# A change to a kernel

A Trainium2 kernel in raw Bass. Each change is traced through the code before it is run; then its result is given, and at the end why.

## The inputs

From the reference program:

~~~python
kernel_name = 'mk_recurrent_d1_jaxref_r8_4da4af'
~~~

The reference program's inputs, by name, type and shape:

~~~text
L0_attn_x: float32 [8, 512, 128]
L0_attn_Wkqv: float32 [4, 128, 384]
L0_attn_Wm1: float32 [4, 128, 256]
L0_attn_bm1: float32 [4, 256]
L0_attn_Wm2: float32 [4, 128, 128]
L0_attn_bm2: float32 [4, 128]
L0_attn_gn_g: float32 [4, 128]
L0_attn_gn_b: float32 [4, 128]
L0_attn_Wf1: float32 [4, 128, 256]
L0_attn_bf1: float32 [4, 256]
L0_attn_Wf2: float32 [4, 256, 128]
L0_attn_bf2: float32 [4, 128]
L0_attn_ln_g: float32 [4, 128]
L0_attn_ln_b: float32 [4, 128]
L0_ffn_gate_w: float32 [128, 8]
L0_ffn_w1: float32 [8, 128, 512]
L0_ffn_b1: float32 [8, 512]
L0_ffn_w2: float32 [8, 512, 128]
L0_ffn_b2: float32 [8, 128]
~~~

## The kernel

This version passes the check below. Parts that the changes do not touch are left out, as marked.

~~~python
import concourse.bass as bass
from concourse import mybir
from contextlib import ExitStack
def retention_moe_kernel(nc, x, Wkqv, Wm1, bm1, Wm2, bm2, gn_g, gn_b, Wf1, bf1, Wf2, bf2, ln_g, ln_b,
                         gate_w, w1, b1, w2, b2, row_floor, out):
    f32 = mybir.dt.float32
    f32r = mybir.dt.float32r
    i32 = mybir.dt.int32
    u32 = mybir.dt.uint32
    ALU = mybir.AluOpType
    ACT = mybir.ActivationFunctionType
    AX = mybir.AxisListType.X
    B, S, D = x.shape
    L = Wkqv.shape[0]
    E, FF = w1.shape[0], w1.shape[2]
    P = 128
    C = S // P
    KF = FF // P
    NT = B * C
    TOK = B * S
    SLOT_TILES = (TOK + E * (P - 1)) // P
# ... lines 22 to 25 left out
    TILES = SLOT_TILES
    TURNS = TILES + TILE_LAG
    RING = 5
    assert D == P and KF == C and B == 2 * L and TILES == 39
    x_slots = nc.dram_tensor("x_slots", [TILES * P, ROW], f32, kind="Internal").ap()
    y_rows = nc.dram_tensor("y_rows", [TOK + TILES * P, D], f32, kind="Internal").ap()
    ctx = ExitStack()
    with ctx:
        def sb(name, shape, dt=f32):
            return ctx.enter_context(nc.sbuf_tensor(name, shape, dt))
        def sem(name):
            return ctx.enter_context(nc.semaphore(name))
        pair = ctx.enter_context(nc.psum_tensor("pair", [P, 2, 512], f32))
        bank = {k: ctx.enter_context(nc.psum_tensor(f"bank{k}", [P, 512], f32)) for k in range(2, 8)}
        x_sb = sb("x_sb", [P, NT, D])
        xn = sb("xn", [P, NT, ROW])
        htok = sb("htok", [P, NT, H1])
        hT = sb("hT", [P, B, S])
# ... lines 44 to 49 left out
        all_f1 = sb("all_f1", [P, L, 2 * D])
# ... lines 51 to 57 left out
        ident = sb("ident", [P, P])
        causal = sb("causal", [P, P])
        before = sb("before", [P, P])
        ones = sb("ones", [P, 2 * P])
# ... lines 62 to 65 left out
        q_sb = sb("q_sb", [P, S])
        A_sb = sb("A_sb", [P, C, P])
        S_sb = sb("S_sb", [P, C - 1, H1])
        u_sb = sb("u_sb", [P, C, D])
        uT_h = sb("uT_h", [P, S], f32r)
        uT_l = sb("uT_l", [P, S], f32r)
        y_h = sb("y_h", [P, S], f32r)
        y_l = sb("y_l", [P, S], f32r)
        gg_sb = sb("gg_sb", [P, S])
        th_sb = sb("th_sb", [P, S])
        y_sb = sb("y_sb", [P, S])
        G_sb = sb("G_sb", [P, 2, S])
        zhat = sb("zhat", [P, 2, C, D])
        rs1 = sb("rs1", [P, C])
        rs2 = sb("rs2", [P, C])
        rs3 = sb("rs3", [P, C])
        ln_st = sb("ln_st", [P, 2, C, 6])
        ln_mv = sb("ln_mv", [P, 2, C, 2])
# ... lines 84 to 100 left out
        gn_bi = sb("gn_bi", [P, 1])
# ... lines 102 to 112 left out
        fill_info = sb("fill_info", [P, TILES, 2])
# ... lines 114 to 127 left out
        tile_at = sb("tile_at", [P, TILES])
# ... lines 129 to 135 left out
        r_te = sb("r_te", [P, TILES, E])
        tile_ef = sb("tile_ef", [P, TILES])
        tile_e = sb("tile_e", [P, TILES], i32)
        xt = [sb(f"xt{i}", [P, D]) for i in range(RING)]
        yt = [sb(f"yt{i}", [P, D]) for i in range(RING)]
        slot_info = sb("slot_info", [P, TILES, 2])
# ... lines 142 to 144 left out
        y_tok = moe_w1[:, :, :].rearrange("p e f -> p (e f)")[:, 0:B * S].rearrange("p (b s) -> p b s", b=B)
# ... lines 146 to 166 left out
        pe_g, pe_a, pe_w2, pe_gn, pe_f1 = sem("pe_g"), sem("pe_a"), sem("pe_w2"), sem("pe_gn"), sem("pe_f1")
# ... lines 168 to 172 left out
        gn_chain, gn_var, gn_rstd, gn_affine = sem("gn_chain"), sem("gn_var"), sem("gn_rstd"), sem("gn_affine")
        gn_done, y_done, G_done = sem("gn_done"), sem("y_done"), sem("G_done")
        z_half, part_made = sem("z_half"), sem("part_made")
        uT_split, y_high, y_split = sem("uT_split"), sem("y_high"), sem("y_split")
        z_done, hg_done, htok_done, hT_done = sem("z_done"), sem("hg_done"), sem("htok_done"), sem("hT_done")
        xt_in = [sem(f"xt_in{i}") for i in range(RING)]
        yt_out = [sem(f"yt_out{i}") for i in range(RING)]
        info_in, yt_weighed = sem("info_in"), sem("yt_weighed")
        w1_in = [sem(f"w1_in{i}") for i in range(RING)]
        pe_xt, xtT_done, pe_h, h_done = sem("pe_xt"), sem("xtT_done"), sem("pe_h"), sem("h_done")
# ... lines 183 to 188 stand in the diff
        def need(eng, s, v):
            if not isinstance(v, int) or v > 0:
                eng.wait_ge(s, v)
        def steps(eng, step, turns, width, lag):
# ... lines 193 to 197 left out
        def at(l, t, late, width, count):
            b, l = (t - late) % width, l + (t - late) // width
            if isinstance(l, int) and (l < 0 or l * width + b >= count):
                return None
            return l * width + b, b, l
        LB = L * B
# ... lines 204 to 207 left out
        EARLY, LATE = range(2)
        PLACES = [(s, place) for s in range(B - 1, LB) for place in (EARLY, LATE)
                  if not (place == EARLY and s in (B, B + 7, B + 14))][:TURNS]
# ... lines 211 to 216 left out
        def turned(count):
            return min(count, TILES)
        def parted(l, t):
            return turn(l, t, EARLY) is not None and l > 0
# ... lines 221 to 223 left out
            return (0, 1) if parted(l, t) else (1, 0)
        def ring(i):
            return i % RING
        def rounds(i):
# ... lines 228 to 236 stand in the diff
                sp.dma_start(x_sb[:, b * C:(b + 1) * C, :],
                             x[b].rearrange("(c p) d -> p c d", p=P)).then_inc(x_in[b], 16)
            load_x(0)
            load_x(1)
# ... lines 241 to 250 left out
            sp.dma_start(all_f1[:, :, :], Wf1.rearrange("l p f -> p l f")).then_inc(f1_in, 16)
# ... lines 252 to 260 left out
            sp.dma_start(slots[:, :, 0:H1],
                         fill.unsqueeze(1).broadcast_to([P, TILES, H1])).then_inc(filled_out, 16)
# ... lines 263 to 287 left out
            for j in range(3, TILES):
                load_tile(j)
            for q in range(RING):
                last = max(i for i in range(TILES) if ring(i) == q)
                sp.wait_ge(yt_out[q], 16 * (rounds(last) + 1))
                sp.wait_ge(w1_in[q], 16 * (rounds(last) + 1))
            for b in range(B):
                sp.dma_start(y_tok[:, b, :].rearrange("p (c d) -> p c d", c=C),
                             y_rows[b * S:(b + 1) * S, :].rearrange("(c p) d -> p c d", p=P)).then_inc(y_in[b], 16)
            for b in range(B - 1):
                sp.wait_ge(dve_out, b + 1)
                sp.dma_start(out[b].rearrange("(c p) d -> p c d", p=P),
                             y_tok[:, b, :].rearrange("p (c d) -> p c d", c=C)).then_inc(out_done, 16)
            for i in range(2):
                sp.wait_ge(dve_out, B + i)
                half = slice(i * S // 2, (i + 1) * S // 2)
                sp.dma_start(out[LAST_B, half].rearrange("(c p) d -> p c d", p=P),
                             y_tok[:, LAST_B, half].rearrange("p (c d) -> p c d", c=C // 2)).then_inc(out_done, 16)
            sp.wait_ge(out_done, 16 * (B + 1))
        @block.gpsimd
        def _(pool):
            pool.memset(ones[:, :], 1.0).then_inc(const_made, 1)
# ... lines 310 to 312 left out
            pool.affine_select(out=ident[:, :], in_=ones[:, 0:P], compare_op=ALU.is_equal, fill=0.0, base=0,
                               pattern=[[-1, P]], channel_multiplier=1).then_inc(const_made, 1)
            pool.affine_select(out=causal[:, :], in_=ones[:, 0:P], compare_op=ALU.is_ge, fill=0.0, base=0,
                               pattern=[[1, P]], channel_multiplier=-1).then_inc(const_made, 1)
            pool.affine_select(out=before[:, :], in_=ones[:, 0:P], compare_op=ALU.is_gt, fill=0.0, base=0,
# ... lines 318 to 320 left out
            pool.iota(fill_info[:, :, 0].bitcast(i32), pattern=[[P, TILES]], base=TOK, channel_multiplier=1)\
                .then_inc(fill_made, 1)
            pool.memset(xn[:, :, D:H1], 1.0).then_inc(col_made, 1)
            pool.memset(htok[:, :, D:H1], 1.0).then_inc(col_made, 1)
# ... lines 325 to 328 left out
            pool.iota(tile_at[:, :], pattern=[[1, TILES]], base=0, channel_multiplier=0,
# ... lines 330 to 343 left out
            def split(whole, high, low):
# ... lines 345 to 347 left out
                pool.tensor_tensor(low, whole, high, ALU.subtract).then_inc(part_made, 1)
# ... lines 349 to 352 left out
            def split_f1(l):
                split(all_f1[:, l, :], f1_parts[:, l, 0, :], f1_parts[:, l, 1, :])
# ... lines 355 to 370 left out
            def step(l, t):
                first = l == 0
                w = at(l, t, 3, B, LB)
                if w and w[0] != LB - 1:
                    n, b, li = w
# ... lines 376 to 379 left out
                    pool.tensor_tensor(zhat[:, b % 2, :, :], zhat[:, b % 2, :, :],
                                       all_lg[:, li, :].unsqueeze(1).broadcast_to([P, C, D]), ALU.mult)\
                        .then_inc(hg_done, 1)
                    pool.wait_ge(hg_done, n + 1)
# ... lines 384 to 389 stand in the diff
                    for k in range(1, L - 1):
                        split_f1(k)
                tile_rows(l, t, LATE)
                if w := at(l, t, 1, B, LB):
# ... lines 394 to 396 left out
                if w := at(l, t, 2, B, LB):
# ... lines 398 to 401 left out
            def tile_rows(l, t, place):
# ... lines 403 to 408 left out
                pool.wait_ge(yt_done, i + 1)
                pool.tensor_scalar(yt[ring(i)][:, :], yt[ring(i)][:, :], slot_info[:, i, 1:2], None, ALU.mult)\
# ... lines 411 to 427 left out
        def _(act):
            act.dma_start(wkqv_sb, Wkqv.rearrange("l p f -> p l f")).then_inc(kqv_in, 16)
            for b in range(B + 1):
                if b < B:
                    act.wait_ge(x_shift, b + 1)
                    for c in range(C - 1):
                        k = b * C + c
                        last = act.activation(xn[:, k, 0:D], x_sb[:, k, :], ACT.Identity, bias=x_nb[:, k:k + 1],
                                              scale=x_rs[:, k:k + 1])
                    last.then_inc(xn_done, 1)
                if b:
                    act.wait_ge(pe_xT, b)
                    act.activation(hT[:, b - 1, :], pair[:, (b - 1) % 2, :], ACT.Copy).then_inc(xT_done, 1)
                if 1 <= b <= L:
                    act.wait_ge(pe_wT, b)
                    need(act, pe_prod, b - 2)
                    act.activation(wT_sb[(b - 1) % 2], bank[2 + (b - 1) % 2][:, 0:3 * D], ACT.Copy)\
                        .then_inc(wT_done, 1)
            def tile_gelu(j):
                if j is not None and 1 <= j <= TILES:
# ... lines 448 to 450 left out
                    for k in range(KF):
                        last = act.activation(h_T[:, k * P:(k + 1) * P], bank[5][:, k * P:(k + 1) * P], ACT.Gelu,
                                              bias=w1_t[ring(i)][:, FF + k:FF + k + 1])
                    last.then_inc(h_done, 1)
            def gate(l, t):
                if w := at(l, t, 1, B, LB):
                    n, b, li = w
# ... lines 458 to 460 left out
                    act.activation(th_sb[:, :], bank[3][:, :], ACT.Tanh, bias=all_par[:, li, GATE_B:GATE_B + 1],
                                   scale=0.5).then_inc(th_done, 1)
                    act.activation(gg_sb[:, :], bank[3][:, :], ACT.Identity, bias=all_par[:, li, GATE_B:GATE_B + 1],
                                   scale=0.5).then_inc(gg_done, 1)
            def layernorm(l, t):
                if w := at(l, t, 3, B, LB):
                    n, b, _ = w
                    act.wait_ge(z_half, n + 1)
                    for c in range(C // 2, C):
                        last = act.activation(zhat[:, b % 2, c, :], bank[7][:, c * D:(c + 1) * D], ACT.Identity,
                                              bias=ln_nb[:, b % 2, c:c + 1], scale=ln_rs[:, b % 2, c:c + 1])
                    last.then_inc(z_done, 1)
            def late_turn_before(l, t):
                if turn(l, t, EARLY) is not None or l * B + t == 0:
                    return None
                return turn(l, t - 1, LATE) if t else turn(l - 1, B - 1, LATE)
            def tanh_y(b):
                act.wait_ge(y_in[b], 16)
                act.activation(th_y[:, b * C:(b + 1) * C, 0:D], y_tok[:, b, :].rearrange("p (c d) -> p c d", c=C),
                               ACT.Tanh).then_inc(e_th, 1)
            def queries(l, t):
                if w := at(l, t, 0, B, LB):
                    act.wait_ge(pe_q, w[0] + 1)
                    act.activation(q_sb[:, :], pair[:, 0, :], ACT.Copy).then_inc(q_done, 1)
            def step(l, t):
                first = l == 0
                ends = l == L
                if not first or t < 2:
                    queries(l, t)
                if parted(l, t):
                    w = at(l, t, 2, B, LB)
                    act.wait_ge(y_done, w[0] + 1)
                    act.activation(y_h[:, :], y_sb[:, :], ACT.Copy).then_inc(y_high, 1)
                if not parted(l, t):
                    gate(l, t)
                layernorm(l, t)
                tile_gelu(late_turn_before(l, t))
                if parted(l, t):
                    gate(l, t)
                if first and t == 1:
                    act.wait_ge(r_shift, 1)
                    act.activation(r_a[:, :, :], r_c[:, :, :], ACT.Exp).then_inc(r_exp, 1)
                tile_gelu(turn(l, t, EARLY))
                if w := at(l, t, 2, B, LB):
                    if w[0] == 0:
                        act.wait_ge(fb_done, 1)
                    for i, k in enumerate(halves(l, t)):
                        act.wait_ge(pe_f1, w[0] * 2 + i + 1)
                        act.activation(G_sb[:, k, :], bank[3 + k][:, :], ACT.Gelu,
                                       bias=all_par[:, w[2], F_B + k:F_B + k + 1]).then_inc(G_done, 1)
                w = at(l, t, 3, B, LB)
                if w and w[0] < LAST_LAYER:
                    n, b, li = w
                    act.wait_ge(pe_zT, n + 1)
                    act.activation(hT[:, b, :], bank[7][:, :], ACT.Identity, bias=all_par[:, li, LN_B:LN_B + 1],
                                   scale=all_par[:, li, LN_G:LN_G + 1]).then_inc(hT_done, 1)
                if l * B + t in TANH_AT:
                    if l * B + t == LB - 2:
                        act.wait_ge(scattered, 16 * NT)
                    for b in TANH_AT[l * B + t]:
                        tanh_y(b)
                if w := at(l, t, 0, B, LB):
                    act.wait_ge(pe_uT, w[0] + 1)
                    act.activation(uT_h[:, :], bank[2][:, :], ACT.Copy).then_inc(uT_done, 1)
                if first and 1 <= t < B - 1:
                    queries(l, t + 1)
                if w := at(l, t, 1, B, LB):
                    act.wait_ge(gn_affine, w[0] + 1)
                    act.activation(y_sb[:, :], bank[6][:, :], ACT.Identity, bias=gn_bi[:, :],
                                   scale=gn_sc[:, :]).then_inc(gn_done, 1)
                if turn(l + (t + 1) // B, (t + 1) % B, EARLY) is not None:
                    tile_gelu(turn(l, t, LATE))
            steps(act, step, L, B, LAG)
        @block.vector
        def _(dve):
            loaded = {}
# ... lines 537 to 540 left out
            def ln_moments(k, b):
                dve.wait_ge(ln_chain, 2 * k + 1)
                for c in range(C):
                    last = dve.bn_aggr(ln_mv[:, b % 2, c, :], ln_st[:, b % 2, c, :])
                last.then_inc(ln_chain, 1)
                dve.wait_ge(ln_chain, 2 * k + 2)
                dve.tensor_scalar(ln_ve[:, b % 2, :], ln_mv[:, b % 2, :, 1], EPS, None, ALU.add)\
                    .then_inc(ln_var, 1)
            def ln_shifts(k, b):
                dve.wait_ge(ln_rstd, k + 1)
                dve.scalar_tensor_tensor(ln_nb[:, b % 2, :], ln_mv[:, b % 2, :, 0], -1.0, ln_rs[:, b % 2, :],
                                         ALU.mult, ALU.mult).then_inc(ln_shift, 1)
# ... lines 553 to 564 left out
            for b in range(B + 1):
                of_b, of_last = slice(b * C, (b + 1) * C), slice((b - 1) * C, b * C)
                if b < B:
                    dve.wait_ge(x_in[b], 16)
                    for c in range(C):
                        last = dve.bn_stats(x_st[:, b * C + c, :], x_sb[:, b * C + c, :])
                    chained = x_step(last)
                if b:
                    dve.wait_ge(x_rstd, b)
                    dve.scalar_tensor_tensor(x_nb[:, of_last], x_mv[:, of_last, 0], -1.0, x_rs[:, of_last],
                                             ALU.mult, ALU.mult).then_inc(x_shift, 1)
# ... lines 576 to 580 left out
                if b:
                    k = b * C - 1
                    dve.wait_ge(x_shift, b)
                    dve.tensor_scalar(xn[:, k, 0:D], x_sb[:, k, :], x_rs[:, k:k + 1], x_nb[:, k:k + 1],
                                      ALU.mult, ALU.add).then_inc(xn_last, 1)
                if b < B:
                    dve.wait_ge(x_chain, chained)
                    dve.tensor_scalar(x_ve[:, of_b], x_mv[:, of_b, 1], EPS, None, ALU.add).then_inc(x_var, 1)
# ... lines 589 to 593 left out
            dve.tensor_scalar(all_par[:, :, GATE_B], bm1T[:, :, 1], 0.5, None, ALU.mult)
# ... lines 595 to 597 left out
            dve.tensor_tensor(all_par[:, :, GN_B], rowsT[:, R_GB:R_GB + L], rowsT[:, R_BF2:R_BF2 + L], ALU.add)
            dve.tensor_copy(all_par[:, :, LN_G], rowsT[:, R_LG:R_LG + L])
            dve.tensor_copy(all_par[:, :, LN_B], rowsT[:, R_LB:R_LB + L]).then_inc(par_done, 1)
            def gelu_bias():
                dve.wait_ge(pe_fb, 1)
                dve.tensor_tensor(all_par[:, :, F_B:F_B + 2], bf1T, bank[7][:, 0:2 * L]
                                  .rearrange("p (l k) -> p l k", k=2), ALU.subtract)
# ... lines 605 to 615 left out
            def shift_logits():
# ... lines 617 to 620 left out
                dve.tensor_tensor(r_c[:, :, :], r_lg[:, :, :], over_e(r_mx[:, :]), ALU.subtract).then_inc(r_shift, 1)
            def choose_expert():
                chain(dve.tensor_tensor(r_oh[:, :, :], r_lg[:, :, :], over_e(r_mx[:, :]), ALU.is_equal))
                chain(dve.tensor_tensor(r_lg[:, :, :], r_oh[:, :, :], over_t(iota_e[:, :]), ALU.mult))
# ... lines 625 to 627 left out
            def expert_weight():
                dve.wait_ge(r_exp, 1)
                chain(dve.tensor_reduce(r_sum[:, :], r_a[:, :, :], AX, ALU.add))
                chain(dve.reciprocal(weight[:, :], r_sum[:, :]))
                dve.tensor_scalar(xn[:, :, H1 + 1], weight[:, :], 0.5, None, ALU.mult).then_inc(half_set, 1)
            prefix = bank[5][:, 0:TE].rearrange("p (t e) -> p t e", e=E)
            total = bank[5][:, TE:2 * TE].rearrange("p (t e) -> p t e", e=E)
            def count_tokens():
                dve.wait_ge(pe_prefix, 1)
                chain(dve.tensor_copy(r_tot[:, :, :], total.rearrange("p t e -> p e t")))
                chain(dve.tensor_tensor_scan(r_cum[:, :, :].rearrange("p e t -> p (e t)"), ones[:, 0:TE],
                                             r_tot[:, :, :].rearrange("p e t -> p (e t)"), 0.0, ALU.mult, ALU.add))
                chain(dve.memset(r_prev[:, :], 0.0))
                chain(dve.tensor_copy(r_prev[:, 1:E], r_cum[:, 0:E - 1, NT - 1]))
                chain(dve.tensor_tensor(r_n[:, :], r_cum[:, :, NT - 1], r_prev[:, :], ALU.subtract))
            def count_tiles():
                chain(dve.tensor_tensor(r_k[:, :, :], r_n[:, :].unsqueeze(2).broadcast_to([P, E, NT]),
                                        filled[:, :].unsqueeze(1).broadcast_to([P, E, NT]), ALU.is_gt))
                chain(dve.tensor_reduce(r_nt[:, :], r_k[:, :, :], AX, ALU.add))
                chain(dve.tensor_tensor_scan(r_end[:, :], ones[:, 0:E], r_nt[:, :], 0.0, ALU.mult, ALU.add))
                chain(dve.tensor_tensor(r_base[:, :], r_end[:, :], r_nt[:, :], ALU.subtract))
                chain(dve.scalar_tensor_tensor(r_base[:, :], r_base[:, :], float(P), r_prev[:, :], ALU.mult, ALU.subtract))
            def find_slots():
                chain(dve.tensor_tensor(r_lg[:, :, :], r_cum[:, :, :].rearrange("p e t -> p t e"), total, ALU.subtract))
                chain(dve.tensor_tensor(r_lg[:, :, :], r_lg[:, :, :], prefix, ALU.add))
                chain(dve.tensor_tensor(r_lg[:, :, :], r_lg[:, :, :], over_t(r_base[:, :]), ALU.add))
                chain(dve.tensor_tensor(r_lg[:, :, :], r_lg[:, :, :], r_oh[:, :, :], ALU.mult))
                chain(dve.tensor_reduce(posf[:, :], r_lg[:, :, :], AX, ALU.add))
                dve.tensor_copy(pos[:, :], posf[:, :]).then_inc(slots_found, 1)
            def find_experts():
                chain(dve.tensor_tensor(r_te[:, :, :], tile_at[:, :].unsqueeze(2).broadcast_to([P, TILES, E]),
                                        r_end[:, :].unsqueeze(1).broadcast_to([P, TILES, E]), ALU.is_ge))
                chain(dve.tensor_reduce(tile_ef[:, :], r_te[:, :, :], AX, ALU.add))
                dve.tensor_scalar(tile_e[:, :], tile_ef[:, :], float(E - 1), None, ALU.min).then_inc(route_done, 1)
            u_pair = pair[:, :, 0:2 * H1].rearrange("p k (c w) -> p k c w", c=2)
            def tokens(v, b):
# ... lines 664 to 681 stand in the diff
                dve.wait_ge(e_silu, B)
                dve.wait_ge(ln_in, 32)
                dve.tensor_tensor(tokens(th_y, LAST_B), y, over_c(all_lg), ALU.mult).then_inc(e_last, 1)
                dve.wait_ge(e_last, 1)
                dve.tensor_tensor(y, y, over_c(all_lb), ALU.mult).then_inc(e_last, 1)
                dve.wait_ge(e_last, 2)
                dve.tensor_tensor(y, y, tokens(x_sb, LAST_B), ALU.add).then_inc(e_last, 1)
            def finish_last():
                for i in range(2):
                    half = slice(i * C // 2, (i + 1) * C // 2)
                    y = y_tok[:, LAST_B, :].rearrange("p (c d) -> p c d", c=C)[:, half, :]
                    g = tokens(th_y, LAST_B)[:, half, :]
                    dve.wait_ge((z_half, z_done)[i], LB)
                    dve.wait_ge(e_last, 3 + i)
                    dve.tensor_tensor(g, zhat[:, LAST_B % 2, half, :], g, ALU.mult).then_inc(e_last, 1)
                    dve.wait_ge(e_last, 4 + i)
                    dve.tensor_tensor(y, y, g, ALU.add).then_inc(dve_out, 1)
            def split_u(l, t):
                if w := at(l, t, 0, B, LB):
                    dve.wait_ge(uT_done, w[0] + 1)
                    dve.tensor_tensor(uT_l[:, :], bank[2][:, :], uT_h[:, :], ALU.subtract).then_inc(uT_split, 1)
            def gn_moments(l, t):
                if w := at(l, t, 1, B, LB):
# ... lines 705 to 708 left out
                    dve.scalar_tensor_tensor(gn_nv[:, :], gn_m[:, 0:1], gn_m[:, 0:1], gn_m[:, 1:2],
                                             ALU.mult, ALU.subtract).then_inc(gn_chain, 1)
                    dve.wait_ge(gn_chain, n * 4 + 2)
                    dve.tensor_scalar(gn_ve[:, :], gn_nv[:, :], -1.0, EPS, ALU.mult, ALU.add).then_inc(gn_var, 1)
            def step(l, t):
                first = l == 0
                ends = l == L
                if w := at(l, t, 0, B, LB):
# ... lines 717 to 719 left out
                    for c in range(1, C - 1):
                        dve.wait_ge(S_part, n * (C - 2) + c)
                        dve.tensor_tensor(S_sb[:, c, :], pair[:, 1, c * H1:(c + 1) * H1], S_sb[:, c - 1, :], ALU.add)\
                            .then_inc(S_part if c < C - 2 else S_done, 1)
                tile_out(l, t, EARLY)
                if parted(l, t):
                    dve.wait_ge(y_high, parted_steps(l, t))
                    dve.tensor_tensor(y_l[:, :], y_sb[:, :], y_h[:, :], ALU.subtract).then_inc(y_split, 1)
                if first and t == 1:
                    choose_expert()
                if first and t == 2:
                    count_tiles()
                if w := at(l, t, 0, B, LB):
                    n, b, _ = w
                    dve.wait_ge(pe_A, n + 1)
                    dve.tensor_tensor(A_sb[:, :, :], pair[:, 0, :].rearrange("p (c i) -> p c i", c=C),
                                      causal[:, :].unsqueeze(1).broadcast_to([P, C, P]), ALU.mult)\
                        .then_inc(A_done, 1)
                if w := at(l, t, 1, B, LB):
# ... lines 739 to 741 left out
                    dve.scalar_tensor_tensor(gg_sb[:, :], th_sb[:, :], 1.0, gg_sb[:, :], ALU.add, ALU.mult)\
                        .then_inc(gt_done, 1)
                if not first:
                    tile_in(l, t, EARLY)
                if w := at(l, t, 1, B, LB):
                    n, b, li = w
                    dve.wait_ge(gt_done, n + 1)
                    dve.wait_ge(pe_a, n + 1)
                    if n == 0:
                        dve.wait_ge(par_done, 1)
                    dve.scalar_tensor_tensor(gg_sb[:, :], bank[2][:, :], all_par[:, li, VAL_B:VAL_B + 1], gg_sb[:, :],
# ... lines 753 to 758 stand in the diff
                    dve.wait_ge(pe_u, n + 1)
                    if isinstance(n, int) and n == 0:
                        dve.wait_ge(floor_in, 16)
                    row_sum = u_pair[:, :, :, D]
# ... lines 763 to 765 left out
                    dve.scalar_tensor_tensor(two(rs2), row_sum, -1.0, two(rs1), ALU.mult, ALU.max)\
# ... lines 767 to 770 left out
                    dve.tensor_tensor(u_sb[:, :, :].rearrange("p (k c) d -> p k c d", k=2), u_pair[:, :, :, 0:D],
                                      rs3[:, :].rearrange("p (k c) -> p k c", k=2).unsqueeze(3)
                                      .broadcast_to([P, 2, C // 2, D]), ALU.mult).then_inc(u_done, 1)
                if w := at(l, t, 1, B, LB):
                    n, b, li = w
# ... lines 776 to 780 left out
                    dve.tensor_tensor(gs[:, 0:1], gs_mv[:, 0:1], all_par[:, li, W2_B:W2_B + 1], ALU.add)\
                        .then_inc(gs_chain, 1)
                    dve.wait_ge(gs_chain, n * 3 + 3)
                    dve.scalar_tensor_tensor(gs[:, 1:2], gs[:, 0:1], gs[:, 0:1], gs_mv[:, 1:2], ALU.mult, ALU.add)\
                        .then_inc(gs_done, 1)
                if first:
                    tile_in(l, t, EARLY)
# ... lines 788 to 790 left out
                    gelu_bias()
                    count_tokens()
                if first and t == 2:
                    find_slots()
# ... lines 795 to 809 stand in the diff
                    dve.tensor_tensor(gn_sc[:, :], gn_rs[:, :], all_par[:, li, GN_G:GN_G + 1], ALU.mult)\
                        .then_inc(gn_chain, 1)
                    dve.tensor_tensor(gn_d[:, :], all_par[:, li, W2_B:W2_B + 1], gn_m[:, 0:1], ALU.subtract)\
                        .then_inc(gn_chain, 1)
# ... lines 814 to 829 stand in the diff
                    need(dve, htok_done, n - 1)
                    dve.wait_ge(ln_shift, n + 1)
                    for c in range(C // 2):
# ... lines 833 to 844 stand in the diff
                    return
                i = j - TILE_LAG
                bias = moe_b2[:, bass.ds(loaded[place_], 1), :].rearrange("p a f -> p (a f)")
                need(dve, yt_out[ring(i)], 16 * rounds(i))
                dve.wait_ge(pe_y, i + 1)
                dve.tensor_tensor(yt[ring(i)][:, :], bank[5][:, 0:D], bias, ALU.add).then_inc(yt_done, 1)
            def tile_expert(l, t, place_):
                j = turn(l, t, place_)
                if j is not None and j >= TILE_LAG:
                    i = j - TILE_LAG
                    loaded[place_] = dve.value_load(tile_e[0:1, i:i + 1], min_val=0, max_val=E - 1)
            def tile_in(l, t, place_):
                j = turn(l, t, place_)
                if j is not None and j < TILES:
                    dve.wait_ge(pe_xt, j + 1)
                    need(dve, pe_h, j)
                    dve.tensor_copy(xtT[:, :], bank[4][:, 0:P]).then_inc(xtT_done, 1)
            steps(dve, step, L, B, LAG)
        @block.tensor
        def _(pe):
            mm = nc.tensor.matmul
            pe.wait_ge(const_made, 6)
            def weights_T(l):
                need(pe, wT_done, l - 1)
                for j, part in enumerate((1, 0, 2)):
                    last = pe.transpose(bank[2 + l % 2][:, j * D:(j + 1) * D],
                                        wkqv_sb[:, l, part * D:(part + 1) * D], ident[:, :])
                last.then_inc(pe_wT, 1)
            def products(l):
                pe.wait_ge(wT_done, l + 1)
                need(pe, prod_done, l - 1)
                dst, src = bank[4 + l % 2], wT_sb[l % 2]
                mm(dst[:, 0:D], src[:, 0:D], src[:, D:2 * D], start=True, stop=True)
                mm(dst[:, D:3 * D], src[:, 2 * D:3 * D], wm1_sb[:, l, :], start=True, stop=True).then_inc(pe_prod, 1)
            def logits(b):
                pe.wait_ge(xT_done, b + 1)
                for c in range(C):
                    k = b * C + c
# ... lines 883 to 891 stand in the diff
                pe.wait_ge(xn_last, b + 1)
                need(pe, xT_done, b - 1)
                for c in range(C):
                    last = pe.transpose(pair[:, b % 2, c * P:(c + 1) * P], xn[:, b * C + c, 0:D], ident[:, :])
# ... lines 896 to 904 left out
                if b < B - 1:
                    keep_warm(1)
# ... lines 907 to 910 left out
                if b == B - 1:
                    pe.wait_ge(rows_in, 16 * 8)
                    pe.transpose(bank[6][:, 0:NROWS], rows[:, :], ident[0:NROWS, 0:NROWS]).then_inc(pe_rows, 1)
# ... lines 914 to 917 left out
            def tile_expert(l, t, place):
                j = turn(l, t, place)
                if j is not None and j >= TILE_LAG:
                    i = j - TILE_LAG
                    loaded[place] = pe.value_load(tile_e[0:1, i:i + 1], min_val=0, max_val=E - 1)
            def tile_back(l, t, place):
# ... lines 924 to 929 left out
                for k in range(KF):
                    last = mm(bank[5][:, 0:D], h_T[:, k * P:(k + 1) * P],
# ... lines 932 to 934 left out
            def tile_front(l, t, place, gelu_read):
# ... lines 936 to 938 left out
                if 1 <= j <= TILES:
# ... lines 940 to 942 left out
                    need(pe, yt_done, i)
                    for k in range(KF):
                        last = mm(bank[5][:, k * P:(k + 1) * P], w1_t[ring(i)][:, k * P:(k + 1) * P], xtT[:, :],
                                  start=True, stop=True)
                    last.then_inc(pe_h, 1)
                if j < TILES:
# ... lines 949 to 951 left out
                    pe.transpose(bank[4][:, 0:P], xt[ring(j)][:, :], ident[:, :]).then_inc(pe_xt, 1)
            def parts_product(dst, weights, cols, high, low, done):
                mm(dst[:, :], weights[:, 0, cols], high[:, :], start=True, stop=False)
                mm(dst[:, :], weights[:, 1, cols], high[:, :], start=False, stop=False)
                mm(dst[:, :], weights[:, 0, cols], low[:, :], start=False, stop=True).then_inc(done, 1)
            def gelu_first(l, t, i):
                if w := at(l, t, 2, B, LB):
                    n, b, li = w
                    k = halves(l, t)[i]
                    if parted(l, t):
                        if b in (0, 7):
                            pe.wait_ge(part_made, parts_made("f1", li))
                        pe.wait_ge(y_split, parted_steps(l, t))
                    else:
                        pe.wait_ge(y_done, n + 1)
                    need(pe, G_done, 2 * n)
                    if k == 0:
                        need(pe, gg_done, n + 2 if not (isinstance(n, int) and n + 2 > LB) else LB)
                    else:
                        if l:
                            need(pe, xtT_done, turned(turns_before(l, t, LATE)))
                    cols = slice(k * D, (k + 1) * D)
                    if parted(l, t):
                        parts_product(bank[3 + k], f1_parts[:, li], cols, y_h, y_l, pe_f1)
                    else:
                        mm(bank[3 + k][:, :], all_f1[:, li, cols], y_sb[:, :], start=True, stop=True).then_inc(pe_f1, 1)
            def zhat_by_feature(l, t):
                w = at(l, t, 3, B, LB)
                if w and w[0] < LAST_LAYER:
                    n, b, _ = w
                    pe.wait_ge(z_done, n + 1)
                    for c in range(C):
                        last = pe.transpose(bank[7][:, c * P:(c + 1) * P], zhat[:, b % 2, c, :], ident[:, :])
                    last.then_inc(pe_zT, 1)
            def u_by_feature(l, t):
                if w := at(l, t, 0, B, LB):
# ... lines 988 to 990 left out
                    for c in range(C):
                        last = pe.transpose(bank[2][:, c * P:(c + 1) * P], u_sb[:, c, :], ident[:, :])
                    last.then_inc(pe_uT, 1)
            def gelu_second(l, t):
                if w := at(l, t, 2, B, LB):
                    n, b, li = w
# ... lines 997 to 999 left out
                    if n == 0:
                        pe.wait_ge(fb_done, 1)
                        pe.wait_ge(f2_in, 16)
                    pe.wait_ge(G_done, 2 * n + 2)
                    for c in range(C):
                        at_c = slice(c * P, (c + 1) * P)
                        mm(bank[7][:, at_c], y_sb[:, at_c], ident[:, :], start=True, stop=False, is_transpose=True)
                        for k in range(2):
                            last = mm(bank[7][:, at_c], G_sb[:, k, at_c], all_f2[:, li, k, :], start=False, stop=k == 1)
                    last.then_inc(pe_z, 1)
            def means(l, t):
                if w := at(l, t, 1, B, LB):
                    n, b, _ = w
                    pe.wait_ge(gs_done, n + 1)
                    need(pe, G_done, 2 * n)
                    pe.wait_ge(gg_done, n + 1)
                    mm(bank[3][:, 0:2], mean_of[:, :], gs[:, :], start=True, stop=True).then_inc(pe_gn, 1)
# ... lines 1017 to 1022 stand in the diff
                    n, b, li = w
                    tok = (lambda c: xn[:, b * C + c, 0:H1]) if first else (lambda c: htok[:, b * C + c, :])
                    if not first:
                        pe.wait_ge(htok_done, n - B + 1)
                        pe.wait_ge(hT_done, n - B + 1)
                    need(pe, u_done, n)
                    for c in range(C - 1):
                        last = mm(pair[:, 1, c * H1:(c + 1) * H1], tok(c)[:, 0:D], tok(c), start=True, stop=True)
                    last.then_inc(pe_S, 1)
                    mm(pair[:, 0, :], next_m[:, li, :], hT[:, b, :], start=True, stop=True).then_inc(pe_q, 1)
                    if start:
                        logits(L)
                if w := at(l, t, 1, B, LB):
                    n, b, li = w
                    pe.wait_ge(uT_split, n + 1)
                    if b == 0:
                        pe.wait_ge(part_made, parts_made("w", li))
                    need(pe, gn_chain, 4 * n - 3)
                    parts_product(bank[3], all_w[:, li], slice(D, 2 * D), uT_h, uT_l, pe_g)
                    parts_product(bank[2], all_w[:, li], slice(0, D), uT_h, uT_l, pe_a)
                n2 = l * B + t - 2
                tile_back(l, t, EARLY)
                if w := at(l, t, 0, B, LB):
                    n, b, _ = w
                    pe.wait_ge(q_done, n + 1)
                    for c in range(C):
                        at_c = slice(c * P, (c + 1) * P)
                        last = mm(pair[:, 0, at_c], hT[:, b, at_c], q_sb[:, at_c], start=True, stop=True)
# ... lines 1051 to 1053 left out
                if first and t == 1:
                    pe.wait_ge(r_shift, 2)
                    oh = r_oh[:, :, :].rearrange("p t e -> p (t e)")
                    mm(bank[5][:, 0:TE], before[:, :], oh, start=True, stop=True)
                    mm(bank[5][:, TE:2 * TE], ones[:, 0:P], oh, start=True, stop=True).then_inc(pe_prefix, 1)
                if not first:
# ... lines 1060 to 1067 stand in the diff
                    n, b, _ = w
                    tok = (lambda c: xn[:, b * C + c, 0:H1]) if first else (lambda c: htok[:, b * C + c, :])
                    pe.wait_ge(A_done, n + 1)
                    pe.wait_ge(S_done, n + 1)
                    for c in range(C):
                        dst = pair[:, c // 2, (c % 2) * H1:(c % 2 + 1) * H1]
                        last = mm(dst, A_sb[:, c, :], tok(c), start=True, stop=c == 0)
                        if c:
                            last = mm(dst, q_sb[:, c * P:(c + 1) * P], S_sb[:, c - 1, :], start=False, stop=True)
# ... lines 1077 to 1080 left out
                if w := at(l, t, 1, B, LB):
                    n, b, li = w
# ... lines 1083 to 1086 left out
                    mm(bank[6][:, :], all_w2[:, li, :], gg_sb[:, :], start=True, stop=True).then_inc(pe_w2, 1)
                if first and t == 1:
                    pe.wait_ge(rows_done, 1)
                    pe.wait_ge(f1_in, 16)
                    for i in range(2 * L):
                        last = mm(bank[7][:, i:i + 1], all_f1[:, i // 2, i % 2 * D:(i % 2 + 1) * D],
                                  rowsT[:, R_BF2 + i // 2:R_BF2 + i // 2 + 1], start=True, stop=True)
# ... lines 1094 to 1099 stand in the diff
                for stage in ((gelu_second, means, u_by_feature) if first and 2 <= t < B - 1 else
                              (means, gelu_second) if l == L else (u_by_feature, gelu_second, means)):
                    stage(l, t)
                tile_front(l, t, LATE, n2 * 2 + 2)
# ... lines 1104 to 1109 left out
def kernel(**inputs):
# ... lines 1111 to 1120 left out
    B, S, D = inputs['L0_attn_x'].shape
    i = np.arange(S, dtype=np.float32).reshape(S // 128, 128).T
    arrays["row_floor"] = np.ascontiguousarray(np.sqrt(np.float32(D)) * (1 + np.sqrt(i))).astype(np.float32)
    args.append(nc.dram_tensor("row_floor", arrays["row_floor"].shape, mb.dt.float32, kind="ExternalInput").ap())
    out = nc.dram_tensor("out", (B, S, D), mb.dt.float32, kind="ExternalOutput").ap()
# ... lines 1126 to 1128 left out
~~~

## The check

Each version is built for the chip and then run in the instruction-level simulator with its race detector on. The run must end, and the outputs must be finite and agree with the reference within bounds. A version can fail by a data race, a semaphore race, a deadlock, NaN or inf, wrong values, a read of memory that it has not written, or a refusal by the build. The simulator fills memory that was never written with NaN and refuses most reads of bytes that still belong to an earlier tile.

## Change 1, to the kernel above

~~~diff
--- before.py
+++ after.py
@@ -183,6 +183,7 @@
         pe_y, yt_done = sem("pe_y"), sem("yt_done")
         y_in = [sem(f"y_in{b}") for b in range(B)]
         half_set, e_th, e_silu = sem("half_set"), sem("e_th"), sem("e_silu")
+        e_mul = sem("e_mul")
         e_s, e_last, dve_out = sem("e_s"), sem("e_last"), sem("dve_out")
         out_done = sem("out_done")
         block = ctx.enter_context(nc.Block())
@@ -228,9 +229,8 @@
             return i // RING
         LAST_B = B - 1
         LAST_LAYER = LB - B
-        TANH_AT = {LB - 2: (0, 1, 2), LB - 1: (3, 4, 5), LB: (6, 7)}
-        SILU_AT = {LB - 2: (0, 1, 2), LB - 1: (3, 4, 5), LB: (6, 7)}
-        OUT_AT = {LB - 1: (0, 1, 2), LB: (3,), LB + 1: (4, 5)}
+        TANH_AT = {LB - 2: (0, 1, 2, 3), LB - 1: (4, 5, 6, 7)}
+        SCALE_AT = {LB - 2: (0, 1), LB - 1: (2, 3), LB: (4, 5)}
         @block.sync
         def _(sp):
             def load_x(b):
@@ -384,6 +384,11 @@
                     pool.tensor_tensor(htok[:, b * C:(b + 1) * C, 0:D], zhat[:, b % 2, :, :],
                                        all_lb[:, li, :].unsqueeze(1).broadcast_to([P, C, D]), ALU.add)\
                         .then_inc(htok_done, 1)
+                for b in SCALE_AT.get(l * B + t, ()):
+                    pool.wait_ge(e_th, b + 1)
+                    pool.wait_ge(htok_done, LB - B + b + 1)
+                    y = y_tok[:, b, :].rearrange("p (c d) -> p c d", c=C)
+                    pool.tensor_tensor(y, y, htok[:, b * C:(b + 1) * C, 0:D], ALU.mult).then_inc(e_mul, 1)
                 tile_rows(l, t, EARLY)
                 scatter(l, t, 0)
                 if first and t == B - 1:
@@ -664,18 +669,21 @@
                 return v[:, b * C:(b + 1) * C, 0:D]
             def silu_y(b):
                 dve.wait_ge(e_th, b + 1)
+                if b < LAST_B - 1:
+                    dve.wait_ge(e_mul, b + 1)
                 y = y_tok[:, b, :].rearrange("p (c d) -> p c d", c=C)
                 dve.scalar_tensor_tensor(y, tokens(th_y, b), 1.0, y, ALU.add, ALU.mult).then_inc(e_silu, 1)
-            def outputs(bs):
-                for b in bs:
-                    dve.wait_ge(e_silu, b + 1)
-                    dve.wait_ge(htok_done, LB - B + b + 1)
-                    y = y_tok[:, b, :].rearrange("p (c d) -> p c d", c=C)
-                    dve.tensor_tensor(y, y, tokens(htok, b), ALU.mult).then_inc(e_s, 1)
-                for b in bs:
-                    dve.wait_ge(e_s, b + 1)
-                    y = y_tok[:, b, :].rearrange("p (c d) -> p c d", c=C)
-                    dve.tensor_tensor(y, y, tokens(x_sb, b), ALU.add).then_inc(dve_out, 1)
+            def scale_y(b):
+                dve.wait_ge(e_silu, b + 1)
+                dve.wait_ge(htok_done, LB - B + b + 1)
+                y = y_tok[:, b, :].rearrange("p (c d) -> p c d", c=C)
+                dve.tensor_tensor(y, y, tokens(htok, b), ALU.mult).then_inc(e_mul, 1)
+            def add_x(b):
+                dve.wait_ge(e_silu, b + 1)
+                if b == LAST_B - 1:
+                    dve.wait_ge(e_mul, b + 1)
+                y = y_tok[:, b, :].rearrange("p (c d) -> p c d", c=C)
+                dve.tensor_tensor(y, y, tokens(x_sb, b), ALU.add).then_inc(dve_out, 1)
             def prepare_last():
                 y = y_tok[:, LAST_B, :].rearrange("p (c d) -> p c d", c=C)
                 over_c = lambda v: v[:, L - 1, :].unsqueeze(1).broadcast_to([P, C, D])
@@ -753,6 +761,9 @@
                                              ALU.add, ALU.mult).then_inc(act_done, 1)
                 if first and t == 1:
                     expert_weight()
+                if l == L and t == 0:
+                    silu_y(2)
+                    add_x(1)
                 tile_expert(l, t, LATE)
                 if w := at(l, t, 0, B, LB):
                     n, b, _ = w
@@ -795,15 +806,53 @@
                 if first and t == 3:
                     find_experts()
                 tile_out(l, t, LATE)
+                s = l * B + t
                 for stage in (gn_moments, split_u) if first and 2 <= t < B - 1 else (split_u, gn_moments):
+                    if stage == gn_moments and s == LB - 2:
+                        silu_y(0)
+                    if stage == gn_moments and s == LB - 1:
+                        silu_y(1)
+                        add_x(0)
                     stage(l, t)
-                if l * B + t in (LB - 1, LB + 1):
-                    outputs(OUT_AT[l * B + t])
-                if l * B + t == LB + 1:
+                if s < LB:
+                    z_stats(l, t)
+                if s == LB:
+                    silu_y(3)
+                gn_shift(l, t)
+                if s == LB:
+                    add_x(2)
+                if s < LB:
+                    z_moments(l, t)
+                    tile_in(l, t, LATE)
+                y_residual(l, t)
+                tile_expert(l + (t + 1) // B, (t + 1) % B, EARLY)
+                if s >= LB:
+                    z_stats(l, t)
+                    z_moments(l, t)
+                if s == LB:
+                    add_x(3)
+                    silu_y(4)
+                if s == LB + 1:
+                    scale_y(LAST_B - 1)
+                    add_x(LAST_B - 1)
+                z_hat(l, t)
+                if s == LB:
+                    silu_y(5)
+                    add_x(4)
+                    silu_y(6)
+                    silu_y(7)
                     prepare_last()
+                    add_x(5)
+                if s == LB + 1:
+                    finish_last()
+            def z_stats(l, t):
                 if w := at(l, t, 2, B, LB):
                     dve.wait_ge(pe_z, w[0] + 1)
                     ln_stats(w[0], w[1])
+            def z_moments(l, t):
+                if w := at(l, t, 2, B, LB):
+                    ln_moments(w[0], w[1])
+            def gn_shift(l, t):
                 if w := at(l, t, 1, B, LB):
                     n, b, li = w
                     dve.wait_ge(gn_rstd, n + 1)
@@ -814,16 +863,12 @@
                     dve.wait_ge(gn_chain, n * 4 + 4)
                     dve.scalar_tensor_tensor(gn_bi[:, :], gn_d[:, :], gn_sc[:, :], all_par[:, li, GN_B:GN_B + 1],
                                              ALU.mult, ALU.add).then_inc(gn_affine, 1)
-                if w := at(l, t, 2, B, LB):
-                    ln_moments(w[0], w[1])
-                if l * B + t == LB + 1:
-                    outputs((LAST_B - 1,))
-                tile_in(l, t, LATE)
+            def y_residual(l, t):
                 if w := at(l, t, 1, B, LB):
                     n, b, _ = w
                     dve.wait_ge(gn_done, n + 1)
                     dve.tensor_tensor(y_sb[:, :], y_sb[:, :], hT[:, b, :], ALU.add).then_inc(y_done, 1)
-                tile_expert(l + (t + 1) // B, (t + 1) % B, EARLY)
+            def z_hat(l, t):
                 if w := at(l, t, 2, B, LB):
                     n, b, _ = w
                     ln_shifts(n, b)
@@ -833,12 +878,6 @@
                         last = dve.tensor_scalar(zhat[:, b % 2, c, :], bank[7][:, c * D:(c + 1) * D],
                                                  ln_rs[:, b % 2, c:c + 1], ln_nb[:, b % 2, c:c + 1], ALU.mult, ALU.add)
                     last.then_inc(z_half, 1)
-                for b in SILU_AT.get(l * B + t, ()):
-                    silu_y(b)
-                if l * B + t == LB:
-                    outputs(OUT_AT[LB])
-                if l * B + t == LB + 1:
-                    finish_last()
             def tile_out(l, t, place_):
                 j = turn(l, t, place_)
                 if j is None or j < TILE_LAG:
@@ -883,9 +922,9 @@
                     last = mm(bank[7][:, k * E:(k + 1) * E], hT[:, b, c * P:(c + 1) * P], gate_sb[:, :],
                               start=True, stop=True)
                 last.then_inc(pe_gate, 1)
-            def keep_warm(count):
+            def keep_warm(count, dst=bank[6]):
                 for _ in range(count):
-                    mm(bank[6][:, 0:2 * P], ident[:, :], ones[:, :], start=True, stop=True)
+                    mm(dst[:, 0:2 * P], ident[:, :], ones[:, :], start=True, stop=True)
             keep_warm(8)
             for b in range(B):
                 pe.wait_ge(xn_done, b + 1)
@@ -1017,6 +1056,7 @@
             def step(l, t):
                 first = l == 0
                 start = first and t == 0
+                s = l * B + t
                 tile_expert(l, t, EARLY)
                 tile_expert(l, t, LATE)
                 if w := at(l, t, 0, B, LB):
@@ -1060,8 +1100,12 @@
                     tile_front(l, t, EARLY, n2 * 2)
                 if parted(l, t):
                     zhat_by_feature(l, t)
-                gelu_first(l, t, 0)
-                gelu_first(l, t, 1)
+                if s == LB:
+                    pe.wait_ge(yt_done, TILES)
+                    keep_warm(4, bank[5])
+                else:
+                    gelu_first(l, t, 0)
+                    gelu_first(l, t, 1)
                 if not parted(l, t):
                     zhat_by_feature(l, t)
                 if w := at(l, t, 0, B, LB):
@@ -1094,6 +1138,11 @@
                     pe.wait_ge(bias1_in, 16)
                     pe.transpose(bank[7][:, 2 * L:2 * L + E * KF], b1_rows[:, :], ident[0:E * KF, 0:E * KF])\
                         .then_inc(pe_fb, 1)
+                if s == LB:
+                    gelu_first(l, t, 0)
+                    gelu_first(l, t, 1)
+                if s == LB + 1:
+                    keep_warm(1, bank[5])
                 tile_back(l, t, LATE)
                 if first:
                     tile_front(l, t, EARLY, n2 * 2 + 2)
~~~

### Trace

**1. The hunks.**
- New semaphore `e_mul`.
- `TANH_AT` becomes {30: 0–3, 31: 4–7}; `SILU_AT` and `OUT_AT` go; `SCALE_AT` = {30: (0,1), 31: (2,3), 32: (4,5)}.
- GpSimd step: `y_tok[b] *= htok[b]`, waits `e_th`, `htok_done`, increments `e_mul`.
- DVE: `silu_y` waits `e_mul` for b<6; `outputs` splits into `scale_y` (`e_mul`) and `add_x` (`dve_out`); `e_s` loses its uses there.
- DVE step: `silu_y(2)`, `add_x(1)` at l==L, t==0.
- DVE step tail: reordered into `z_stats`, `gn_shift`, `z_moments`, `y_residual`, `z_hat`, with silu and add calls at s=30..33.
- Two hunks cut the old body into those functions and drop the old `outputs` and `silu_y` calls.
- `keep_warm` takes `dst`.
- PE: `s` defined; at s==LB waits `yt_done` ≥ TILES, warms bank[5], and defers `gelu_first`; at LB+1 warms bank[5] once.

**2. Sizes.** LAST_B−1 = 6 gives B=8, L=4, LB=32. TILES=39 with TOK=8·S fits S=512, E=8: (4096+1016)//128=39. So C=4, NT=32. Steps run to s=33 (`l * B + t == LB + 1` already appears in the old code). At step s, `at(…,k,…)` gives n=s−k.

**3. `htok_done` on GpSimd.** The late-3 block increments `htok_done` for n=s−3, except n=31, so after step s the count is s−2.
- s=30: count 28, needs 25 and 26.
- s=31: count 29, needs 27 and 28.
- s=32: count 30, needs 29 and 30.

The increment is issued earlier in the same step, so no self-wait hangs. `scale_y(6)` at DVE s=33 needs 31, from GpSimd s=33 (n=30), fed by `z_done` for n=30, which follows `z_half` at DVE s=32. That is satisfiable.

**4. Order on `y_tok[b]`.** For b<6 the order is tanh read (`e_th`), GpSimd multiply (`e_mul` b+1), silu, then add. `add_x` waits `e_silu` ≥ b+1, and `silu_y` is issued in order 0,1,2,…,7, so the counts match. The product y·h·(1+tanh y) is only reordered, and the tanh reads the unscaled y because GpSimd waits `e_th`. The DMA write of `y_tok[b]` precedes `e_th` through `act.wait_ge(y_in[b], 16)`. The GpSimd operands are all fp32 SBUF, which is legal.

**5. Can two increments meet one `e_mul` wait?** GpSimd posts six increments. DVE posts the seventh in `scale_y(6)` at s=33, after `silu_y(5)` at s=32 waited `e_mul` ≥ 6. `add_x(6)` waits ≥ 7, which only that increment gives. Closed by `dve.wait_ge(e_mul, b + 1)` in `silu_y(5)`.

**6. `dve_out` order.** The adds are 0 (s=31), then 1, 2, 3, 4, 5 (s=32, with `prepare_last` before 5), 6 (s=33), then the two halves of `finish_last`. This matches the SP waits b+1, then 8 and 9. `prepare_last` waits `e_silu` ≥ 8 directly after `silu_y(7)`.

**7. When are the last tiles done?** PLACES runs over s=7..31, two places each, minus three, giving 47, cut to TURNS=39+TILE_LAG. TILE_LAG is left out.
- Turns are 0,1 (s=7), 2 (s=8), 3–14 (s=9–14), 15 (s=15), 16–27 (s=16–21), 28 (s=22), 29–40 (s=23–28), 41–42 (s=29).
- With lag 2 the last turn is LATE at s=28; with lag 3 or 4 it falls at s=29.
- The old code ran tanh at s=30, which already needed all `yt_out`. So all turns come at or before s=30, and no tile work is left at s=32.
- `pe.wait_ge(yt_done, TILES)` is therefore met, and it orders the warm writes to bank[5] after the last `tile_out` read. The last `tile_gelu` read precedes `pe_y`, which precedes `yt_done`.
- The s=33 warm write follows on the same queue, and nothing reads bank[5] afterwards.

**8. Deadlock around s=30..32?**
- ACT s=30 tanh 0–3 comes after `pe_zT` for n=27 and before `uT_h` (n=30). It needs the `y_in` DMAs, which need `yt_out`.
- GpSimd s=30 waits `e_th` ≥ 1 and 2 before `tile_rows`, `scatter` and its late-1 and late-2 blocks (rstd work for n=29 and n=28).
- Does ACT need those before tanh at s=30? Before tanh it needs `y_done` 29 (DVE s=29), `pe_g`, `z_half` 28 (DVE s=29), `pe_f1` for n=28 and `pe_zT`. All come from step 29 work or early PE s=30.
- Those PE instructions wait `A_done`, `S_done` and `act_done`, which are early in DVE s=30, ahead of `silu_y(0)`.
- `scattered` ≥ 16·NT must come from scatters before s=30. The scatter of x rows precedes tile loads from s=7, so that holds if the name means that scatter; its lines are left out.
- DVE s=30: `split_u` needs `uT_done` after tanh, then `silu_y(0)` needs `e_mul` 1, then `gn_moments`. No cycle.
- s=31: GpSimd needs `e_th` 3 and 4, done at s=30.
- s=32: GpSimd needs `e_th` 5 and 6, from ACT s=31, and `htok_done` 30, from `z_done` n=29 at ACT s=32. DVE `silu_y(2)` and `silu_y(3)` need `e_mul` 3 and 4, from s=31.
- `gn_shift` at s=32 waits `gn_rstd` 32 from the late-1 block of GpSimd s=32, behind scales 4 and 5. Those depend on ACT `layernorm`, which waits `z_half` 30 from DVE s=31. Free.

**9. Deferred `gelu_first` at s=32 (n=30).** It now follows the `pe_w2` matmul. `gate` at ACT s=32 precedes the G activations, so `act_done` and `pe_w2` do not need `pe_f1`. The bank[3] write keeps its `gg_done` ≥ 32 wait, and `y_split` is posted early in DVE s=32. PE then runs `means` (needs `G_done` 62 and `gs_done` 32) and `gelu_second`.

**10. DVE reordering at s≥32.** `z_stats` moves after `y_residual`.
- At s=32, `y_residual` (n=31) waits `gn_done` 32, and ACT writes `y_sb` after `gn_affine` 32.
- `gelu_second` for n=30 reads `y_sb` in `mm(bank[7][:, at_c], y_sb[:, at_c], ident…)`.
- Previously DVE waited `pe_z` (n+1=31) before issuing `gn_affine`, which ordered that read before ACT's overwrite.
- Now at s==LB `gn_shift` runs without `z_stats` ahead of it.

**11. Does another wait cover it?**
- `gn_affine` 32 depends on `gn_rstd`, then `gn_var`, then `pe_gn` 32 from `means`.
- For l==L the PE order is `(means, gelu_second)`, so `pe_gn` is posted before the `y_sb` reads are even issued.
- ACT's write waits only `gn_affine`. Its earlier waits at s=32 are `pe_f1` (before `means`) and no `pe_zT`, since n=29 ≥ LAST_LAYER=24.
- The hidden lines of `gn_moments` (705–708) hold waits and one `gn_chain` increment. At s=32 a `pe_z` wait there is not shown.
- So the PE read of `y_sb` (n=30) and the ACT write of `y_sb` (n=31) have no ordering in the printed lines. For s<32 the `z_stats` wait still closes it.

**12. Weighing.** The semaphore counts and dependency cycles close. The remaining fault is the write-after-read on `y_sb` at s=32: `gelu_second` reads it while ACT's `activation(y_sb…)` is no longer held behind `pe_z`. The missing order exists on every schedule, so the race detector is expected to report a data race first.

Verdict before the run: it fails with a data race (chance of passing: 7 in 100).

### Result

The version failed with a data race.

~~~text
RaceCondition: Single-core race (core 0)
WRITE(y_sb) without proper synchronization with prior op READ(y_sb) which is PE instruction #1921, but this WRITE is only synchronized with PE instructions through #1920.
Prior Instruction I-9857 :  PE Matmult wait:S[G_done]>=62 out=[dt.float32@bank7_set:[[512, 128], [1, 128]]] in=[dt.float32@ident_set:[[128, 128], [1, 128]], dt.float32@y_sb_set:[[512, 128], [1, 128]]] start_tensor_calc=True stop_tensor_calc=False is_transpose=True tile_size=(128, 128) tile_position=(0, 0) 
Current Instruction I-2433 : ACT Activation wait:S[gn_affine]>=32 out=[dt.float32@y_sb_set:[[512, 128], [1, 512]]] in=[dt.float32@bank6_set:[[512, 128], [1, 512]], dt.float32@gn_bi_set:[[1, 128], [1, 1]], dt.float32@gn_sc_set:[[1, 128], [1, 1]], 0] func=ActivationFunctionType.Identity  update:S[gn_done]++1
~~~

## Trying a fix

Steps 10 to 12 found this fault: the READ is I-9857, the y_sb transpose of gelu_second for n = 30; the WRITE is I-2433, held only by gn_affine >= 32 and so through PE #1920. One repair is to put pe_z >= 31 before that WRITE. A wait on ACT keeps the new DVE order.

~~~diff
--- before.py
+++ after.py
@@ -532,4 +532,6 @@
                 if w := at(l, t, 1, B, LB):
                     act.wait_ge(gn_affine, w[0] + 1)
+                    if ends:
+                        act.wait_ge(pe_z, w[0])
                     act.activation(y_sb[:, :], bank[6][:, :], ACT.Identity, bias=gn_bi[:, :],
                                    scale=gn_sc[:, :]).then_inc(gn_done, 1)
~~~

At s = 32 w[0] is 31, and pe_z reaches 31 after all reads of gelu_second for n = 30. That stage needs G_done 62, which ACT posts before the new wait, so no cycle appears in the printed lines. The DVE write in y_residual follows through gn_done. Earlier steps keep their z_stats wait. The later pe_z increment is in PE order. What remains is a second fault behind left-out lines, such as an alias of th_y. Chance of passing: 85 in 100.

The patched version passed the check.

The run confirms that `act.wait_ge(pe_z, w[0])` closes the reported race; the patched version was not run on a chip. The patch cures the fault. It gives up the overlap of ScalarE's last `y_sb` write, and so of `y_residual` behind it, with `gelu_second` for n = 30; `z_stats` in that step waits `pe_z` >= 31 with or without the patch. The same wait on DVE just before the last `gn_affine` increment would serve too.

## Why change 1 failed

The rule comes from the Trainium skill, "Trainium Architecture — The Big Picture": engines run in parallel and only semaphores order them. Before the change, DVE's `dve.wait_ge(pe_z, w[0] + 1)` stood ahead of the `gn_affine` increment on the same queue and held ScalarE back. On a chip nothing stops the n=31 values from replacing `y_sb` while TensorE reads n=30; how often is not run.

The trace in hindsight. The forecast was right. Steps 10 and 11 decided it. Four side claims are false, and none touches the verdict. Step 2 has the steps run to s=33, but `finish_last` waits `z_done` >= 32, and ScalarE's `layernorm` posts the increment for n=31 at s=34. Step 8 has ScalarE wait `pe_zT` for n=27 at s=30, but that wait stands under `w[0] < LAST_LAYER` and 27 ≥ 24, so it is not issued. Step 8 also says that the TensorE instructions ScalarE needs before tanh wait `A_done`, `S_done` and `act_done`; `pe_g` and `pe_f1` are posted before TensorE reaches `pe.wait_ge(A_done, n + 1)` and the `pe_w2` matmul in that step. Step 9 has `y_split` posted at s=32, but `PLACES` holds no step past s=31, so there is no EARLY turn, `parted` is false and `gelu_first` waits `y_done` instead.

Step 11 rested on left-out lines of `gn_moments`; the message settles that they hold no wait covering that read. Its list of ScalarE's earlier TensorE waits was likely short of the left-out wait in `gate`, which changes nothing. Steps 7 and 8 rested on the unprinted `TILE_LAG`, `scatter` and GpSimd rstd lines; the patched version leaves that schedule alone and passes, so those doubts close for the check.

To carry over. When a stage is moved later on one engine, in all steps or only in some, list the waits that move with it and check each access by another engine that was ordered only through such a wait and a later increment on the same queue.
